# A change to a kernel

A Trainium2 kernel in Tile. Each change is traced through the code before it is run; then its result is given, and at the end why.

## The inputs

From the reference program:

~~~python
kernel_name = 'mk_sandwich_d1_jaxref_r4_36db59'
~~~

The reference program's inputs, by name, type and shape:

~~~text
L0_attn_x: float32 [8, 512, 512]
L0_attn_W_dkv: float32 [512, 128]
L0_attn_b_dkv: float32 [128]
L0_attn_W_dq: float32 [512, 128]
L0_attn_b_dq: float32 [128]
L0_attn_W_uk: float32 [128, 0]
L0_attn_b_uk: float32 [0]
L0_attn_W_uv: float32 [128, 512]
L0_attn_b_uv: float32 [512]
L0_attn_W_uq: float32 [128, 0]
L0_attn_b_uq: float32 [0]
L0_attn_W_qr: float32 [128, 512]
L0_attn_b_qr: float32 [512]
L0_attn_W_kr: float32 [512, 512]
L0_attn_b_kr: float32 [512]
L0_attn_W_o: float32 [512, 512]
L0_attn_b_o: float32 [512]
L0_ffn_SU_ug: float32 [512]
L0_ffn_SU_dp: float32 [2048]
L0_ffn_Wscale_ug: float32 [4096]
L0_ffn_Wscale_dp: float32 [512]
L0_ffn_W_up: float32 [2048, 512]
L0_ffn_W_gate: float32 [2048, 512]
L0_ffn_W_down: float32 [512, 2048]
~~~

## The kernel

This version passes the check below. Parts that the changes do not touch are left out, as marked.

~~~python
import math
from contextlib import ExitStack
import concourse.bass as bass
import concourse.tile as tile
from concourse import mybir
from concourse.bass import ds, ts
from concourse.masks import make_identity
from concourse._compat import with_exitstack
F32 = mybir.dt.float32
BF16 = mybir.dt.bfloat16
I32 = mybir.dt.int32
AF = mybir.ActivationFunctionType
ALU = mybir.AluOpType
AX = mybir.AxisListType
P = 128
NB, S, D = 8, 512, 512
DH, GH = 32, 4
NK = D // P
NT = S // P
INTER = 2048
NI = INTER // P
EPS = 1e-5
QSCALE = 1.0 / math.sqrt(DH)
C_BDKV, C_BDQ, C_BKR, C_BQR = 0, 1, 2, 6
# ... lines 25 to 45 left out
):
    nc = tc.nc
    PSUM = bass.MemoryType.PSUM
    const = ctx.enter_context(tc.tile_pool(name="const", bufs=1))
    stat = ctx.enter_context(tc.tile_pool(name="stat", bufs=12))
    dram = ctx.enter_context(tc.tile_pool(name="x1", bufs=1, space=bass.MemoryType.DRAM))
    x1d = [dram.tile([S, D], F32, name=f"x1d{b}", tag=f"x1d{b}") for b in range(NB)]
# ... lines 53 to 59 left out
    wsdp_bc = const.tile([P, D], F32, name="wsdp_bc")
    su = const.tile([P, NK, 1], F32, name="su")
    wsu = const.tile([P, NI], F32, name="wsu")
    bqs = const.tile([P, NK], F32, name="bqs")
    def scales():
        nc.vector.tensor_scalar_mul(bqs, pv[:, C_BQR : C_BQR + NK], QSCALE)
        nc.vector.tensor_scalar_mul(su[:, :, 0], pv[:, C_SU : C_SU + NK], 1.0 / math.sqrt(D))
# ... lines 67 to 70 left out
    qkv = ctx.enter_context(tc.tile_pool(name="a_qkv", bufs=2))
    xpool = ctx.enter_context(tc.tile_pool(name="a_x", bufs=1))
    xt_p = ctx.enter_context(tc.tile_pool(name="a_xt", bufs=2))
    def bn(dst, src, name):
        st = stat.tile([P, 6], F32, tag="st", name=f"st_{name}")
        nc.vector.bn_stats(out=st, in_=src)
        nc.vector.bn_aggr(out=dst, in_=st)
# ... lines 78 to 91 left out
    NP = NB // 2
# ... lines 93 to 97 left out
    wdd = dram.tile([P, NI * D], F32, name="wdd", tag="wdd")
    def room_of(u, name):
        pool, tag = (xpool, "x") if u % 3 == 0 else (xt_p, "xT")
        return pool.tile([P, NT, D], F32, tag=tag, name=name).rearrange("p t d -> p (t d)")
    def load_unit(p, i, what):
        t = room_of(units.index((p, i, what)), f"w_{p}_{i}_{what}")
        w = t.rearrange("p (s k m) -> p s k m", k=2, m=P)
        wt[p, i, what] = w
        for h in range(2):
            nc.sync.dma_start(
                out=w[:, 2 * h : 2 * h + 2].rearrange("p s k m -> p (s k) m"),
                in_=wsrc[what][:, ts(i + h * NH, P)].rearrange("(k p) m -> p k m", p=P),
# ... lines 110 to 116 left out
    rows = [(b, t) for b in range(NB) for t in range(NT)]
    room = {}
    xrow, xflat, xb = {}, {}, {}
    def in_load(j):
        b, t = rows[j]
        xrow[j] = room["xin"](f"xin_{b}_{t}")
        nc.sync.dma_start(out=xrow[j], in_=x1d[b][ts(t, P), :])
# ... lines 124 to 127 left out
    def in_shift(j):
        xr_, mv, rs = xrow[j]
        xrow[j] = xr_, rs, shift_of(mv, rs, 1, f"f{j}")
    def in_norm(j):
        xr_, rs, sh = xrow[j]
        nc.scalar.activation(xr_, xr_, AF.Identity, bias=sh[:, 0:1], scale=rs[:, 0:1])
        xrow[j] = xr_
    def in_step(j, had, n):
        if had:
            in_had(j)
            if j + 2 < n:
                in_shift(j + 2)
            return
        in_flip(j)
        if j + 3 < n:
            in_load(j + 3)
        if j + 1 < n:
            in_norm(j + 1)
        if j + 2 < n:
            in_stats(j + 2)
    def in_flip(j):
        ps = room["bank"](f"fxt_{j}").rearrange("p (k q) -> p k q", k=NK)
        for k in range(NK):
            nc.tensor.transpose(ps[:, k, :], xrow[j][:, ts(k, P)], ident)
        xflat[j] = room["flat"](f"xflat_{j}")
        nc.vector.tensor_mul(xflat[j], ps, su.to_broadcast([P, NK, P]))
    def in_had(j):
        b, t = rows[j]
        if t == 0:
            if b < 4:
                xb[b] = qkv.tile([P, NK, S], F32, tag=("kT", "qT")[b % 2], name=f"xb_{b}")
            else:
                xb[b] = home[b - 4] if b < 6 else xb[b - 6]
        ps = room["bank"](f"fxh_{j}").rearrange("p (k q) -> p k q", k=NK)
        nc.tensor.matmul(ps, lhsT=h128, rhs=xflat[j], start=True, stop=True)
# ... lines 163 to 169 left out
        d = xb[b][:, :, ts(t, P)]
# ... lines 171 to 173 left out
    def operand(p, k):
# ... lines 175 to 179 left out
        if p == 0 and k < 2:
            home.append(qkv.tile([P, NT, D], F32, tag="v", name=f"T{k + 1}"))
        if p == 0:
            o[f"T{k + 1}"] = home[k % 2][:, 2 * (k // 2) : 2 * (k // 2) + 2]
        else:
            b, half = [(0, 0), (0, 1), (1, 1), (1, 0)][k]
            o[f"T{k + 1}"] = xb[2 * p - 2 + b][:, 2 * half : 2 * half + 2]
        a, b = [(b12, b11), (b22, o.get("T1")), (b22, b12), (b21, o.get("T2"))][k]
        nc.vector.tensor_sub(o[f"T{k + 1}"], a, b)
    with ExitStack() as actx:
        wa = actx.enter_context(tc.tile_pool(name="wa", bufs=1))
        row = actx.enter_context(tc.tile_pool(name="a_row", bufs=4))
        cproj = actx.enter_context(tc.tile_pool(name="a_c", bufs=1))
        rp = actx.enter_context(tc.tile_pool(name="a_rope", bufs=3))
        pp = actx.enter_context(tc.tile_pool(name="a_p", bufs=1))
        fo = actx.enter_context(tc.tile_pool(name="a_fold", bufs=1))
        op = actx.enter_context(tc.tile_pool(name="a_o", bufs=2))
        sm = actx.enter_context(tc.tile_pool(name="a_sm", bufs=2))
        ps_s = actx.enter_context(tc.tile_pool(name="ps_s", bufs=3, space=PSUM))
        ps_o = actx.enter_context(tc.tile_pool(name="ps_o", bufs=1, space=PSUM))
        ps_f = actx.enter_context(tc.tile_pool(name="ps_f", bufs=1, space=PSUM))
        rdram = actx.enter_context(
            tc.tile_pool(name="rd", bufs=2, space=bass.MemoryType.DRAM)
        )
        actx.enter_context(tc.manual_schedule())
        xs, xr = {}, {}
        def load_x(b, by=1):
            xs[b] = xpool.tile([P, NT, D], F32, tag="x", name=f"x{b}")
            xv = x[b].rearrange("(c p) d -> p c d", p=P)
            for c in range(0, NT, by):
                nc.sync.dma_start(out=xs[b][:, c : c + by, :], in_=xv[:, c : c + by, :])
        def load_row(b, t):
            if b < NB - 1:
                xr[b, t] = row.tile([P, D], F32, tag="xr", name=f"xr_{b}_{t}", bufs=2)
            else:
                xr[b, t] = fo.tile(
                    [P, D], F32, tag="wwza"[t], name=f"xr_{b}_{t}", bufs=2 - t // 2
                )
            nc.sync.dma_start(out=xr[b, t], in_=x[b, ts(t, P), :])
        nc.vector.memset(wsdp_bc, 1.0)
        busy = ps_f.tile([P, S], F32, tag="f", name="busy")
        def keep_busy(n):
            for _ in range(n):
                nc.tensor.matmul(
                    busy[:, 0:P], lhsT=wsdp_bc[:, 0:P], rhs=wsdp_bc[:, P : 2 * P], start=True, stop=True
                )
        load_x(0)
        keep_busy(11)
        wdkv_sb = wa.tile([P, NK, P], F32, name="wdkv_sb")
        wdq_sb = wa.tile([P, NK, P], F32, name="wdq_sb")
        wkr_sb = wa.tile([P, NK, D], F32, name="wkr_sb")
        wuv_sb = wa.tile([P, D], F32, name="wuv_sb")
        wqr_sb = wa.tile([P, D], F32, name="wqr_sb")
        wo_sb = wa.tile([P, NK, D], F32, name="wo_sb")
        cs = wa.tile([P, 2, S], F32, name="cs")
        nc.sync.dma_start(out=wkr_sb, in_=wkr.rearrange("(k p) m -> p k m", p=P))
        nc.sync.dma_start(out=wdq_sb, in_=wdq.rearrange("(k p) m -> p k m", p=P))
        nc.sync.dma_start(out=wqr_sb, in_=wqr)
        nc.sync.dma_start(out=cs, in_=rope)
        ident_b = wa.tile([P, P], BF16, name="ident_b")
        ones_b = wa.tile([P, P], BF16, name="ones_b")
        ones_f = wa.tile([P, DH], F32, name="ones_f")
        bo3 = wa.tile([P, D], BF16, name="bo3")
        parts = []
        for i in range(2):
            parts.append(wa.tile([P, NT, GH, DH], BF16, name=f"parts{i}"))
        swap = [(i + DH // 2) % DH for i in range(DH)]
        xn, xT, cT, qT, kT, vv = {}, {}, {}, {}, {}, {}
        end = []
        def bank(wide, name):
            if wide or end:
                return ps_s.tile([P, 2, S], F32, tag="s", name=name)[:, 0, :]
            return ps_f.tile([P, S], F32, tag="f", name=name)
        made, small = [], []
        def out_bias_in():
            lin = row.tile([P, S], F32, tag="y", name="bo_in")
            nc.sync.dma_start(out=lin, in_=b_o.partition_broadcast(P))
# ... lines 257 to 262 left out
            made.append((lin, rep, repv))
        def out_bias():
            lin, rep, repv = made.pop()
            ps = bank(False, "ps_bo")
            for k in range(NK):
                nc.tensor.matmul(
                    ps, lhsT=repv[:, k, :], rhs=wo_sb[:, k, :], start=(k == 0), stop=(k == NK - 1)
                )
            nc.scalar.copy(rep, ps)
            small.append(lambda: nc.vector.tensor_add(lin, rep, lin))
            hi = row.tile([P, S], F32, tag="y", name="bo_hi")
            def upper_row():
                nc.vector.tensor_single_scalar(
                    hi.bitcast(I32), lin.bitcast(I32), -65536, op=ALU.bitwise_and
                )
            def keep(src, r):
                if r == 0:
                    nc.vector.tensor_scalar_mul(bo3, src, ident[:, 0:1])
                else:
                    nc.vector.scalar_tensor_tensor(
                        bo3, src, ident[:, r : r + 1], bo3, ALU.mult, ALU.add
                    )
            for r in range(2):
                small.append(upper_row)
                small.append(lambda r=r: keep(hi, r))
                small.append(lambda: nc.vector.tensor_sub(lin, lin, hi))
            small.append(lambda: keep(lin, 2))
        stats = {}
        def x_stats(b, t):
            if t == 0:
                stats[b] = stat.tile([P, NT, 2], F32, tag="mvx", name=f"mvx_{b}")
            bn(stats[b][:, t, :], xs[b][:, t, :], f"x{b}_{t}")
            if t == NT - 1:
                stats[b] = stats[b], inverse_std(stats[b], NT, f"x{b}")
# ... lines 297 to 299 left out
        def x_norm(b, t):
            rs, sh = stats[b]
            xn[b, t] = row.tile([P, D], F32, tag="xn", name=f"xn_{b}_{t}", bufs=3)
            nc.scalar.activation(
                xn[b, t], xs[b][:, t, :], AF.Identity, bias=sh[:, t : t + 1], scale=rs[:, t : t + 1]
            )
        def x_flip(b, t, wide=False):
            if t == 0:
                xT[b] = xt_p.tile([P, NK, S], F32, tag="xT", name=f"xT_{b}")
            ps = bank(wide, f"xt_{b}_{t}").rearrange("p (k q) -> p k q", k=NK)
            for k in range(NK):
                nc.tensor.transpose(ps[:, k, :], xn[b, t][:, ts(k, P)], ident)
            def leave():
                nc.scalar.copy(xT[b][:, :, ts(t, P)], ps)
            if wide:
                return leave
            leave()
        def compress(b, what, wide=False):
            w, col = {"ckv": (wdkv_sb, C_BDKV), "cq": (wdq_sb, C_BDQ)}[what]
            ps = bank(wide, f"ps_{what}_{b}")
            for k in range(NK):
                nc.tensor.matmul(
                    ps, lhsT=w[:, k, :], rhs=xT[b][:, k, :], start=(k == 0), stop=(k == NK - 1)
                )
            c = cproj.tile([P, S], F32, tag=what, name=f"{what}_{b}")
            nc.scalar.activation(c, ps, AF.Identity, bias=pv[:, col : col + 1])
            cT[b, what] = c
        def rotate(dst, ps, bias, scale, name, first=None, second=None):
            lin = rp.tile([P, S], F32, tag="lin", name=f"lin_{name}")
            nc.scalar.activation(lin, ps, AF.Identity, bias=bias, scale=scale)
            rotation(dst, lin, name, first, second)
        def rotation(dst, lin, name, first=None, second=None):
            def rest():
                rot = rp.tile([P, S], F32, tag="rot", name=f"rot_{name}", bufs=2)
                nc.vector.stream_shuffle(rot, lin, swap)
                (first or nc.gpsimd).tensor_mul(lin, lin, cs[:, 0, :])
                (second or nc.gpsimd).tensor_mul(rot, rot, cs[:, 1, :])
# ... lines 337 to 345 stand in the diff
            ps = bank(wide, f"ps_k_{b}_{g}")
            for k in range(NK):
                nc.tensor.matmul(
                    ps,
                    lhsT=wkr_sb[:, k, ts(g, P)],
                    rhs=xT[b][:, k, :],
                    start=(k == 0),
                    stop=(k == NK - 1),
                )
            rotate(
                kT[b][:, g, :], ps, pv[:, C_BKR + g : C_BKR + g + 1], 1.0, f"k{b}_{g}",
            )
        def query(b, g, wide=False):
            if g == 0:
                qT[b] = qkv.tile([P, NK, S], F32, tag="qT", name=f"qT_{b}")
            ps = bank(wide, f"ps_q_{b}_{g}")
            nc.tensor.matmul(
                ps, lhsT=wqr_sb[:, ts(g, P)], rhs=cT[b, "cq"], start=True, stop=True
            )
            rotate(
                qT[b][:, g, :], ps, bqs[:, g : g + 1], QSCALE, f"q{b}_{g}",
                *([nc.vector] * 2 if wide and b == g == 0 else []),
            )
        def value(b, t, wide=False):
            if t == 0:
                vv[b] = qkv.tile([P, NT, D], F32, tag="v", name=f"v_{b}")
            ps = bank(wide, f"ps_v_{b}_{t}")
            nc.tensor.matmul(
                ps, lhsT=cT[b, "ckv"][:, ts(t, P)], rhs=wuv_sb, start=True, stop=True
            )
            nc.scalar.copy(vv[b][:, t, :], ps)
        NF = D // 16
        folds = []
        def fold_load(n):
            w = fo.tile([P, NI, NF], F32, tag="w", name=f"fw_{n}", bufs=2)
            nc.sync.dma_start(
                out=w, in_=w_downT[:, ts(n, NF)].rearrange("(c p) m -> p c m", p=P)
            )
            folds.append((n, w))
        def fold(wide=False):
            n, w = folds.pop(0)
            ps = bank(wide, f"fd_{n}").rearrange("p (c m) -> p c m", c=NI)
            nc.tensor.matmul(ps, lhsT=h128, rhs=w, start=True, stop=True)
            z = fo.tile([P, NI, NF], F32, tag="z", name=f"fz_{n}")
            nc.scalar.copy(z, ps)
            fold_levels(n, w, z)
        def fold_levels(n, w, z):
            a = fo.tile([P, NI, NF], F32, tag="a", name=f"fa_{n}")
            def level(src, dst, h):
                sv = src.rearrange("p (a t b) n -> p a t (b n)", t=2, b=h)
                dv = dst.rearrange("p (a t b) n -> p a t (b n)", t=2, b=h)
                nc.vector.tensor_add(dv[:, :, 0, :], sv[:, :, 0, :], sv[:, :, 1, :])
                nc.vector.tensor_sub(dv[:, :, 1, :], sv[:, :, 0, :], sv[:, :, 1, :])
            def keep():
                nc.sync.dma_start(
                    out=wdd.rearrange("p (c m) -> p c m", c=NI)[:, :, ts(n, NF)], in_=w
                )
            levels.extend(
                [
                    lambda: level(z, a, 1),
                    lambda: level(a, z, 2),
                    lambda: level(z, a, 4),
                    lambda: level(a, w, 8),
                    keep,
                ]
            )
        levels = []
        HC = S // 2
        split_in_two = {}
        def half(h, ps, fn, b, what):
            cols = ts(h, HC)
            if fn is fold:
                n, w = folds[0]
                if h == 0:
                    split_in_two["z"] = fo.tile([P, NI, NF], F32, tag="z", name=f"fz_{n}")
                z = split_in_two["z"]
                blocks = ts(h, NI // 2)
                pv_ = ps.rearrange("p (c m) -> p c m", m=NF)
                nc.tensor.matmul(pv_, lhsT=h128, rhs=w[:, blocks, :], start=True, stop=True)
                def leave():
                    nc.scalar.copy(z[:, blocks, :], pv_)
                    if h == 1:
                        folds.pop(0)
                        fold_levels(n, w, z)
                return leave
            if fn is value:
                if what == h == 0:
                    vv[b] = qkv.tile([P, NT, D], F32, tag="v", name=f"v_{b}")
                nc.tensor.matmul(
# ... lines 435 to 440 stand in the diff
                w, bias = wkr_sb[:, :, ts(what, P)], pv[:, C_BKR + what : C_BKR + what + 1]
                if h == 0:
                    split_in_two["k"] = rp.tile([P, S], F32, tag="lin", name=f"lin_k{b}_{what}")
                dst = split_in_two["k"]
            else:
                w, col = {"ckv": (wdkv_sb, C_BDKV), "cq": (wdq_sb, C_BDQ)}[what]
                bias = pv[:, col : col + 1]
                if h == 0:
                    cT[b, what] = cproj.tile([P, S], F32, tag=what, name=f"{what}_{b}")
                dst = cT[b, what]
            for k in range(NK):
                nc.tensor.matmul(
                    ps, lhsT=w[:, k, :], rhs=xT[b][:, k, cols], start=k == 0, stop=k == NK - 1
                )
            def leave():
                nc.scalar.activation(dst[:, cols], ps, AF.Identity, bias=bias)
                if fn is key and h == 1:
                    rotation(kT[b][:, what, :], dst, f"k{b}_{what}")
            return leave
        brow, nms, pt, o_ps, o_sb, rec = {}, {}, {}, {}, {}, {}
        NG = NB * NK
        def row_max(n, qc):
            b, g = divmod(n, NK)
            if qc == 0:
                nms[n] = sm.tile([P, NT, GH], F32, tag="nm", name=f"nm_{n}")
            sp = [
                ps_s.tile([P, 2, S], F32, tag="s", name=f"s_{n}_{qc}_{h}") for h in range(2)
            ]
            for j in range(GH):
                rows = slice(j * DH, (j + 1) * DH)
                nc.tensor.matmul(
                    sp[j // 2][:, j % 2, :],
                    lhsT=qT[b][rows, g, ts(qc, P)],
# ... lines 474 to 495 left out
        def scores_t(n, c):
# ... lines 497 to 509 left out
            for j in range(GH):
                rows = slice(j * DH, (j + 1) * DH)
                nc.tensor.matmul(
                    sp[j // 2][:, j % 2, :],
                    lhsT=kT[b][rows, g, ts(c, P)],
                    rhs=qT[b][rows, g, :],
# ... lines 516 to 518 left out
            def weight(h):
                pt[n, c, h] = pp.tile(
                    [P, 2, S], F32, tag=f"p{c % 2}{h}", name=f"p_{n}_{c}_{h}", bufs=3 - c % 2
# ... lines 522 to 577 left out
        def divide(n):
            b, g = divmod(n, NK)
            if g == 0:
                oT[b] = op.tile([P, NK, S], F32, tag="oT", name=f"oT_{b}", bufs=1)
            nc.vector.tensor_mul(oT[b][:, g, :], o_sb[n], rec[n])
        def out_part(ps, b, qc, k):
            if k == 0:
                nc.tensor.matmul(ps, lhsT=ones_b, rhs=bo3, start=True, stop=False)
            nc.tensor.matmul(
                ps,
                lhsT=oT[b][:, k, ts(qc, P)],
# ... lines 589 to 592 left out
        def out_copy(ps, b, qc):
            ys[b, qc] = row.tile([P, D], F32, tag="y", name=f"y_{b}_{qc}")
            nc.scalar.copy(ys[b, qc], ps)
        def out_proj(b, qc):
            ps = bank(False, f"ps_y_{b}_{qc}")
# ... lines 598 to 600 left out
        def out_stats(b, qc):
# ... lines 602 to 604 left out
            if b < NB - 1:
# ... lines 606 to 609 left out
        def residual(b, qc):
            y, rs, sh = ys.pop((b, qc))
            nc.scalar.activation(y, y, AF.Identity, bias=sh[:, 0:1], scale=rs[:, 0:1])
            nc.gpsimd.tensor_add(y, xr[b, qc], y)
            ys[b, qc] = y
        def store(b, qc):
            nc.sync.dma_start(out=x1d[b][ts(qc, P), :], in_=ys.pop((b, qc)))
# ... lines 617 to 622 left out
        for t in range(NT):
            mv0.append(stat.tile([P, NT, 2], F32, tag="mvx", name=f"mvx_0_{t}"))
            bn(mv0[t][:, 0, :], xs[0][:, t, :], f"x0_{t}")
            norm0.append(inverse_std(mv0[t], 1, f"x0_{t}"))
# ... lines 627 to 630 left out
        for t in range(NT):
            xn[0, t] = row.tile([P, D], F32, tag="xn", name=f"xn_0_{t}", bufs=3)
            rs, sh = norm0[t]
            nc.scalar.activation(
                xn[0, t], xs[0][:, t, :], AF.Identity, bias=sh[:, 0:1], scale=rs[:, 0:1]
# ... lines 636 to 638 left out
            leaves.append(x_flip(0, t, True))
# ... lines 640 to 642 left out
        load_x(1, NT)
# ... lines 644 to 651 left out
        nc.vector.tensor_copy(ident_b, ident)
        for m in parts:
            nc.vector.memset(m, 0.0)
        key(0, 0, True)
        turn()
        compress(0, "cq", True)
        for t in range(NT - 1):
            x_stats(1, t)
        query(0, 0, True)
        turn()
        x_stats(1, NT - 1)
        key(0, 1, True)
        query(0, 1, True)
        turn()
        row_max(0, 0)
        row_max(0, 1)
        compress(0, "ckv", True)
        x_shift(1)
        row_max(0, 2)
        value(0, 0)
        value(0, 1, True)
        row_max(0, 3)
        for t in range(3):
            x_norm(1, t)
        key(0, 2)
        split(0)
        turn()
        row_max(1, 0)
        bias_rows(0)
        query(0, 2)
# ... lines 682 to 753 stand in the diff
        room["flat"] = lambda name: rp.tile([P, S], F32, tag="lin", name=name).rearrange(
            "p (k q) -> p k q", k=NK
        )
        room["a"] = room["flat"]
        room["z"] = lambda name: rp.tile([P, S], F32, tag="rot", name=name, bufs=2).rearrange(
            "p (k q) -> p k q", k=NK
        )
        room["bank"] = lambda name: bank(False, name)
# ... lines 762 to 771 stand in the diff
            if b > 0 and i - 2 in OUT:
                out_shift(b - 1, OUT[i - 2])
# ... lines 774 to 785 stand in the diff
            if b == NB - 1 and i == NK * NT - AHEAD + 1:
                end.append(True)
            second = scores_t(n, c)
# ... lines 789 to 802 stand in the diff
                bias_rows(n + 1)
                second()
            if c == 1 and n < NG - 1 or c == 3 and n < NG - 2:
                add_up(n, c)
            if n > NG - NK:
                if c == 1:
# ... lines 809 to 816 stand in the diff
            if u < NG * NT:
                row_max(*divmod(u, NT))
# ... lines 819 to 833 stand in the diff
            if b == NB - 2 and i == 8:
                for j in range(3):
                    in_load(j)
            elif b == NB - 2 and i == 11:
                in_stats(0)
                in_stats(1)
            elif b == NB - 2 and i == 13:
                in_shift(0)
                in_shift(1)
            elif b == NB - 2 and i == 14:
                in_norm(0)
            elif b == NB - 1 and 2 <= i < 5:
                load_unit(*units[i - 2])
            elif b == NB - 1 and 12 <= i:
# ... lines 848 to 856 stand in the diff
        weighed(NG - 1)
        b = NB - 1
        last = [
            ps_s.tile([P, 2, S], F32, tag="s", name=f"ps_y_{b}_{h}") for h in range(2)
        ]
        last = [last[qc // 2][:, qc % 2, :] for qc in range(NT)]
        while levels:
            levels.pop(0)()
        in_had(6)
        for k in range(NK):
            if k == 1:
                in_flip(7)
            elif k == 2:
                in_had(7)
                divide(NG - 2)
                sums(NG - 1, APART[NG - 1])
                divide(NG - 1)
            for qc in range(NT):
                out_part(last[qc], b, qc, k)
        for k in range(4):
            operand(0, k)
        for qc in range(NT):
            out_copy(last[qc], b, qc)
            out_stats(b, qc)
        for qc in range(NT):
            out_shift(b, qc)
        for qc in range(NT):
            y, rs, sh = ys.pop((b, qc))
            nc.vector.tensor_scalar(y, y, rs[:, 0:1], sh[:, 0:1], ALU.mult, ALU.add)
            nc.gpsimd.tensor_add(y, xr[b, qc], y)
            nc.gpsimd.dma_start(out=x1d[b][ts(qc, P), :], in_=y)
    fctx = ctx.enter_context(ExitStack())
    fctx.enter_context(tc.manual_schedule())
    fw = fctx.enter_context(tc.tile_pool(name="fw", bufs=1, reuse_waits="tile"))
    fs = fctx.enter_context(tc.tile_pool(name="fs", bufs=1, reuse_waits="tile"))
    ps_y = fctx.enter_context(tc.tile_pool(name="ps_y", bufs=1, space=PSUM, reuse_waits="tile"))
    ps_u = fctx.enter_context(tc.tile_pool(name="ps_u", bufs=4, space=PSUM, reuse_waits="tile"))
    def ubank(name):
        return ps_u.tile([P, S], F32, tag="u", name=name)
    room["xin"] = lambda name: fw.tile([P, D], F32, tag="xin", name=name, bufs=3)
# ... lines 897 to 903 left out
    def tt_tile(name):
        return fs.tile([P, 7 * P], F32, tag="tt", name=name, bufs=8)
    def pr_tile(name):
        return fs.tile([P, 2, S], F32, tag="pr", name=name, bufs=6)
# ... lines 908 to 959 left out
    psy0 = [ps_y.tile([P, D], F32, tag=f"y{t}", name=f"psy_0_{t}") for t in range(NT)]
# ... lines 961 to 963 left out
    wd_order = [f for b in range(NB - 1) for f in order_of(b)]
    wds = []
    def wd_load():
        if len(wds) < len(wd_order):
            t = fw.tile([P, D], F32, tag="wd", name=f"wd_{len(wds)}", bufs=3)
            nc.sync.dma_start(out=t, in_=wdd[:, ts(wd_order[len(wds)], D)])
            wds.append(t)
    wd_last = []
    def wd_load_last():
        n = len(wd_last)
        if n % 4 == 0:
            pool, tag = [(qkv, "kT"), (qkv, "qT"), (xt_p, "xT"), (xt_p, "xT")][n // 4]
            wd_home.append(
                xb[2 + n // 4] if n < 8 else pool.tile([P, NT, D], F32, tag=tag, name=f"wdl_{n // 4}")
            )
        wd_last.append(wd_home[-1][:, n % 4])
        nc.sync.dma_start(out=wd_last[n], in_=wdd[:, ts(order_of(NB - 1)[n], D)])
# ... lines 981 to 984 left out
    room["bank"] = ubank
    def product(p, i, what, n):
        w, rhs = wt[p, i, what], ops[p][OPERAND[n]]
        ps = ubank(f"{what}{n}_{p}_{i}")
# ... lines 989 to 994 left out
    def deep(p, i, n, gate, up, copied, place):
# ... lines 996 to 1000 left out
        def small(m):
# ... lines 1002 to 1004 left out
        if not inner:
            inner.extend(
                fs.tile([P, 2, HS], F32, tag="sig", name=f"inner{k}", bufs=4) for k in range(4)
            )
        turn = stream.index((p, i, n)) % 3
        m1, u2, m5, u3 = inner[0][:, 0], inner[0][:, 1], inner[1 + turn][:, 0], inner[1 + turn][:, 1]
        nc.scalar.copy(m1, small(1))
        nc.vector.tensor_add(gate[:, :HS], small(2), m1)
        place(1)
        nc.vector.tensor_add(u2, small(6), m1)
        nc.scalar.copy(m5, small(5))
        copied()
        place(2)
        nc.vector.tensor_add(u3, small(7), u2)
        nc.gpsimd.tensor_add(up[:, HS:], u3, m5)
        nc.vector.tensor_add(gate[:, HS:], small(3), u2)
        nc.gpsimd.tensor_add(gate[:, HS:], gate[:, HS:], m5)
        place(3)
        nc.vector.tensor_add(up[:, :HS], small(4), u3)
    gs = {}
    waiting = {b: [] for b in range(NB)}
# ... lines 1026 to 1029 left out
    def scale(b, f, c, s):
# ... lines 1031 to 1033 left out
        waiting[b].append((f, g, home, now[0]))
    def activate(s, c, f):
        nc.scalar.activation(s, c, AF.Silu, scale=pv[:, C_WSG + f : C_WSG + f + 1])
    def seven(p, i, what, filler, middle, hook):
        def use(c, b, half):
            f = i + half * NH
            if what == "g":
                gs[b, f] = fs.tile([P, S], F32, tag="sig", name=f"s_{b}_{f}", bufs=4)
                activate(gs[b, f], c, f)
            else:
                scale(b, f, c, gs.pop((b, f)))
# ... lines 1045 to 1073 left out
    def down_parts():
        b = turn_of[0]
        if b == NB - 1 or not waiting[b] or waiting[b][0][3] >= now[0]:
            return []
        f, g, home, _ = waiting[b].pop(0)
# ... lines 1079 to 1083 left out
        def part(t):
            if len(ys_) == t:
                ys_.append(ps_y.tile([P, D], F32, tag=f"y{t}", name=f"psy_{b}_{t}"))
            nc.tensor.matmul(
                ys_[t], lhsT=g[:, ts(t, P)], rhs=w, start=n == 0, stop=n == NI - 1
# ... lines 1089 to 1091 left out
            if t == NT - 1:
                free.append(home)
# ... lines 1094 to 1102 left out
    def finish(b, t, ps):
        if t == 0:
            fy[b] = fs.tile([P, NT, D], F32, tag="fy", name=f"fy_{b}")
# ... lines 1106 to 1109 left out
        mv = stat.tile([P, NT, 2], F32, tag="mvo", name=f"mvo_{b}", bufs=2)
        r, sr = [], []
        def residuals(t):
            for t in (t, t + 1):
                r.append(fs.tile([P, D], F32, tag=f"xres{t % 2}", name=f"xres_{b}_{t}"))
                nc.sync.dma_start(out=r[t], in_=x1d[b][ts(t, P), :])
        def norms(t):
            bn(mv[:, t, :], y[:, t], f"o{b}_{t}")
            if t == NT - 1:
                sr.append(inverse_std(mv, NT, f"o{b}"))
                residuals(0)
        def shift():
            sr.append(shift_of(mv, sr[0], NT, f"o{b}"))
        def close(t):
            rs, sh = sr
            nc.scalar.activation(
                y[:, t], y[:, t], AF.Identity, bias=sh[:, t : t + 1], scale=rs[:, t : t + 1]
            )
            nc.gpsimd.tensor_add(y[:, t], r[t], y[:, t])
            nc.sync.dma_start(out=out[b, ts(t, P), :], in_=y[:, t])
            if t == 1:
                residuals(2)
        for t in range(NT):
            ends.append(("vector", lambda t=t: norms(t)))
        ends.append(("vector", shift))
        for t in range(NT):
            ends.append(("scalar", lambda t=t: close(t)))
    def proceed(by=None):
        if ends and by in (None, ends[0][0]):
# ... lines 1139 to 1145 left out
    def prepare(p, i, n, at):
# ... lines 1147 to 1164 left out
        for kind in todo.get((i, n, at), ()):
            make(q, *kind)
    def make(q, kind, *which):
        if kind == "ops":
            ops[q] = {"B11": xb[2 * q][:, 0:2], "B21": xb[2 * q][:, 2:4], "B22": xb[2 * q + 1][:, 2:4]}
        elif kind == "tt":
            n, *k = which
            for k in k or range(3):
                deep_operand(q, n, k)
        elif kind == "T":
            operand(q, *which)
        else:
            deep_last(q, *which)
# ... lines 1178 to 1180 left out
    def pair(p, i, inputs):
        bA, bB = 2 * p, 2 * p + 1
        before = dict(rest_of)
# ... lines 1184 to 1189 left out
        def end(c, b, f):
            scale(b, f, c[:, 1], c[:, 0])
        def copied(n):
            if n in (1, 2, 6) and before:
                silu(*before[{1: "c22", 2: "c12", 6: "c21"}[n]])
            elif n == 5:
                silu(pr[2], bA, i)
            elif n in (7, 4):
                proceed("scalar")
            for fn in after.pop((n, 0), ()):
                fn()
        def place(n, at):
            if at in PARTS[n]:
                part()
            key = n, at
            if late and key in ((1, 2), (2, 2), (2, 3)):
                late.pop(0)()
            elif before and key in ((2, 2), (6, 3), (5, 1)):
                end(*before[{2: "c22", 6: "c12", 5: "c21"}[n]])
            elif key in ((6, 1), (6, 2)) and i > 0:
                nc.vector.tensor_add(pr[2][:, at - 1], pr[2][:, at - 1], pr[1][:, at - 1])
            elif key == (7, 1):
                end(pr[2], bA, i)
            elif key in ((1, 2), (7, 2), (4, 2)):
                proceed("vector")
            for fn in after.pop(key, ()):
                fn()
            prepare(p, i, n, at)
        after = {}
# ... lines 1219 to 1231 left out
        for n in ORDER:
            now[0] += 1
            q = stream.index((p, i, n))
# ... lines 1235 to 1245 left out
            pr[n] = new.get(n, new[1])
            deep(
                p, i, n, pr[n][:, 0], pr[n][:, 1], lambda n=n: copied(n), lambda at, n=n: place(n, at)
# ... lines 1249 to 1251 left out
            elif n == 6:
                add(6, 6, 1)
            elif n == 5:
                add(5, 5, 6)
            elif n == 7:
                add(6, 6, 7)
                add(7, 7, 5)
            elif n == 3:
                add(3, 3, 5)
            elif n == 4:
# ... lines 1262 to 1265 left out
    first = 2 * NT
    for _ in range(3):
        wd_load()
    for u, (p, i, what) in enumerate(units):
# ... lines 1270 to 1283 left out
        def middle():
            while steps:
                in_step(*steps.pop(0))
# ... lines 1287 to 1289 left out
        def hook(n):
            if sums and n != 1:
                sums.pop(0)()
            if u == 2 and n in (1, 2):
                in_stats(first + n - 1)
# ... lines 1295 to 1304 left out
            if n == 5 and len(steps) > 1:
                in_step(*steps.pop(0))
# ... lines 1307 to 1309 left out
        if u == 2:
            in_shift(first)
            in_shift(first + 1)
            in_norm(first)
        down()
    for p in range(1, NP):
        for i in range(NH):
            inputs = []
            if p + 1 < NP:
                for s in range(CUTS[i], CUTS[i + 1]):
                    inputs.append((2 * NT * (p + 1) + s // 2, s % 2, len(rows)))
# ... lines 1321 to 1324 left out
    for _ in range(8):
# ... lines 1326 to 1328 left out
    for k, (c, b, f) in rest_of.items():
        scale(b, f, c[:, 1], c[:, 0])
    b = NB - 1
    blocks = [g for _, g, _, _ in waiting[b]]
    assert order_of(b) == [f for f, _, _, _ in waiting[b]]
    def down_rows(ps, t, lo, hi):
        for n in range(lo, hi):
            nc.tensor.matmul(
                ps, lhsT=blocks[n][:, ts(t, P)], rhs=wd_last[n], start=n == 0, stop=n == NI - 1
            )
    def end_rows(ps, t, eng):
# ... lines 1340 to 1345 left out
        nc.scalar.activation(y, y, AF.Identity, bias=sh[:, 0:1], scale=rs[:, 0:1])
        eng.tensor_add(y, rest[t], y)
        nc.sync.dma_start(out=out[b, ts(t, P), :], in_=y)
# ... lines 1349 to 1351 left out
    ps = ubank("psz_0")
# ... lines 1353 to 1359 left out
    for t in range(NT):
        rest.append(fs.tile([P, D], F32, tag="sig", name=f"xres_{b}_{t}", bufs=4))
        nc.sync.dma_start(out=rest[t], in_=x1d[b][ts(t, P), :])
# ... lines 1363 to 1367 left out
        ps = following
# ... lines 1369 to 1384 left out
def kernel(**inputs):
# ... lines 1386 to 1389 left out
    at = lambda n: a["L0_attn_" + n]
    ff = lambda n: a["L0_ffn_" + n]
    packed = [at("b_dkv"), at("b_dq"), at("b_kr"), at("b_qr"), ff("SU_ug"), ff("SU_dp"), ff("Wscale_ug"), at("b_uv")]
    given = {
        "x": at("x"),
        "wdkv": at("W_dkv"),
        "wdq": at("W_dq"),
        "wkr": at("W_kr"),
        "wuv": at("W_uv"),
        "wqr": at("W_qr"),
        "wo": at("W_o"),
        "b_o": at("b_o"),
# ... lines 1402 to 1411 left out
    for name, v in given.items():
        v = np.ascontiguousarray(v)
        arrays[f"in_{name}"] = v
        args.append(
            nc.dram_tensor(f"in_{name}", v.shape, mybir.dt.from_np(v.dtype), kind="ExternalInput").ap()
        )
    args.append(nc.dram_tensor("out_0", (NB, S, D), F32, kind="ExternalOutput").ap())
# ... lines 1419 to 1422 left out
~~~

## The check

Each version is built for the chip and then run in the instruction-level simulator with its race detector on. The run must end, and the outputs must be finite and agree with the reference within bounds. A version can fail by a data race, a semaphore race, a deadlock, NaN or inf, wrong values, a read of memory that it has not written, or a refusal by the build. The simulator fills memory that was never written with NaN and refuses most reads of bytes that still belong to an earlier tile. Tile gives a tile its slot at its first write; tiles of one tag take their slots in the order in which the code first writes them, while other ready work may be reordered; a deadlock over slots is found when the kernel is built.

## Change 1, to the kernel above

~~~diff
--- before.py
+++ after.py
@@ -337,9 +337,11 @@
                 (first or nc.gpsimd).tensor_add(dst, lin, rot)
             turns.append(rest)
         turns = []
-        def turn():
+        def turn(one=False):
             while turns:
                 turns.pop(0)()
+                if one:
+                    return
         def key(b, g, wide=False):
             if g == 0:
                 kT[b] = qkv.tile([P, NK, S], F32, tag="kT", name=f"kT_{b}")
@@ -435,6 +437,22 @@
                     ps, lhsT=cT[b, "ckv"][:, ts(what, P)], rhs=wuv_sb[:, cols], start=True, stop=True
                 )
                 return lambda: nc.scalar.copy(vv[b][:, what, cols], ps)
+            if fn is query:
+                if what == h == 0:
+                    qT[b] = qkv.tile([P, NK, S], F32, tag="qT", name=f"qT_{b}")
+                if h == 0:
+                    split_in_two["q"] = rp.tile([P, S], F32, tag="lin", name=f"lin_q{b}_{what}")
+                dst = split_in_two["q"]
+                nc.tensor.matmul(
+                    ps, lhsT=wqr_sb[:, ts(what, P)], rhs=cT[b, "cq"][:, cols], start=True, stop=True
+                )
+                def leave():
+                    nc.scalar.activation(
+                        dst[:, cols], ps, AF.Identity, bias=bqs[:, what : what + 1], scale=QSCALE
+                    )
+                    if h == 1:
+                        rotation(qT[b][:, what, :], dst, f"q{b}_{what}")
+                return leave
             if fn is key:
                 if what == h == 0:
                     kT[b] = qkv.tile([P, NK, S], F32, tag="kT", name=f"kT_{b}")
@@ -682,72 +700,75 @@
         turn()
         row_max(1, 1)
         x_flip(1, 0)
-        BETWEEN = {
-            0: (x_flip, 1, 1), 1: (x_flip, 1, 2), 2: (x_flip, 1, 3), 7: (query, 1, 0),
-            8: (query, 1, 1), 9: (query, 1, 2), 10: (query, 1, 3), 13: (x_flip, 2, 0),
-        }
-        BEHIND = {7: (out_proj, -1, 0), 8: (out_proj, -1, 1), 9: (out_proj, -1, 2), 10: (out_proj, -1, 3)}
-        HALVES = {
-            15: ((value, 1, 1), (key, 1, 3)), 1: ((value, 0, 2), (compress, 1, "cq")),
-            3: ((value, 0, 3), (key, 1, 0)), 5: ((fold, 0, None), (key, 1, 1)),
-            11: ((fold, 0, None), (compress, 1, "ckv")), 13: ((value, 1, 0), (key, 1, 2)),
-        }
-        FIRST_BETWEEN = {
-            0: (x_flip, 1, 1), 1: (x_flip, 1, 2), 4: (x_flip, 1, 3), 9: (query, 1, 1),
-            12: (query, 1, 3), 13: (x_flip, 2, 0),
-        }
-        FIRST_BEHIND = {
-            0: (value, 0, 2), 1: (key, 0, 3), 2: (query, 0, 3), 3: (value, 0, 3),
-            5: (compress, 1, "cq"), 6: (key, 1, 0), 7: (query, 1, 0), 9: (key, 1, 1),
-            11: (query, 1, 2), 12: (compress, 1, "ckv"),
-        }
+        plan = {}
+        def put(b, i, place, *work):
+            if len(work) == 1 or work[1] < NB:
+                plan.setdefault((NK * NT * b + i, place), []).append(work)
+        def both(b, i, small_, large):
+            large = large if large[1] < NB else None
+            small_ = small_ if len(small_) == 1 or small_[1] < NB else None
+            if large and small_:
+                for h in range(2):
+                    put(b, i + h, "behind", halves, 0, h, small_, large)
+            elif small_:
+                put(b, i, "behind", *small_)
+        def halves(_, h, small_, large):
+            ps = bank(False, f"ps_{large[0].__name__}_{large[1]}_{large[2]}_{h}")
+            both_ = [(*small_, None, None)[:3], large]
+            for leave in [half(h, ps[:, ts(n, HC)], *which) for n, which in enumerate(both_)]:
+                leave()
+        both(0, 0, (value, 0, 2), (key, 0, 3))
+        put(0, 2, "behind", query, 0, 3)
+        put(0, 3, "behind", value, 0, 3)
+        both(0, 4, (fold,), (compress, 1, "cq"))
+        both(0, 6, (query, 1, 0), (key, 1, 0))
+        put(0, 8, "behind", out_bias)
+        both(0, 9, (query, 1, 1), (key, 1, 1))
+        put(0, 11, "beside", query, 1, 2)
+        put(0, 11, "behind", compress, 1, "ckv")
+        both(0, 12, (value, 1, 0), (key, 1, 2))
+        put(0, 14, "beside", query, 1, 3)
+        put(0, 14, "behind", key, 1, 3)
+        for t in range(3):
+            put(0, 15 + t, "beside", value, 1, t + 1)
+        both(0, 15, (fold,), (compress, 2, "cq"))
+        for t, i in enumerate((0, 1, 4)):
+            put(0, i, "between", x_flip, 1, t + 1)
+        for t, i in enumerate((9, 12, 13, 16)):
+            put(0, i, "between", x_flip, 2, t)
+        for b in range(1, NB):
+            both(b, 1, (query, b + 1, 0), (key, b + 1, 0))
+            both(b, 3, (query, b + 1, 1), (compress, b + 1, "ckv"))
+            if b < NB - 1:
+                both(b, 5, (fold,), (key, b + 1, 1))
+            for t in range(NT):
+                put(b, 7 + t, "beside", value, b + 1, t)
+                put(b, 7 + t, "behind", out_proj, b - 1, t)
+            both(b, 11, (query, b + 1, 2), (key, b + 1, 2))
+            both(b, 13, (query, b + 1, 3), (key, b + 1, 3))
+            if b < NB - 1:
+                both(b, 15, (fold,), (compress, b + 2, "cq"))
+            for t, i in enumerate((8, 9, 12, 13)):
+                put(b, i, "between", x_flip, b + 2, t)
+        put(NB - 1, 3, "behind", fold)
+        put(NB - 1, 8, "beside", fold)
         OUT = {7: 0, 8: 1, 9: 2, 10: 3}
         APART = {n: (0, 2) for n in range(NG - NK, NG - 2)}
         APART[NG - 2], APART[NG - 1] = (0, 2, 3), (0, 1, 2, 3)
-        FOLDS = [4, 10, 15, NK * NT * (NB - 1) + 2]
-        READ = [0, 7, 12]
-        READ += [NK * NT * b + i for b in range(1, NB - 1) for i in (2, 8)]
-        READ.append(NK * NT * (NB - 1) - 1)
-        TWO = (7, 8, 9, 10, 12, 15)
-        def halves(b, i):
-            for first, h in ((i, 0), ((i - 1) % (NK * NT), 1)):
-                if first not in HALVES or b == 0 and i < 13:
-                    continue
-                small_, large = HALVES[first]
-                d = -1 if first > i else 0
-                live = [
-                    (fn, b + n + d, what)
-                    for fn, n, what in (small_, large)
-                    if (b < NB - 1 if fn is fold else b + n + d < NB)
-                ]
-                if not live:
-                    return
-                if len(live) == 1:
-                    fn, *which = live[0]
-                    if h == 0:
-                        fn(*which)
-                    return
-                ps = bank(False, f"ps_{live[1][0].__name__}_{live[1][1]}_{live[1][2]}_{h}")
-                for leave in [half(h, ps[:, ts(n, HC)], *which) for n, which in enumerate(live)]:
-                    leave()
-        def piece(table, b, i, wide=False):
-            if b == 0 and table is BEHIND and i == 8:
-                out_bias()
-            pieces = table if b else FIRST_BETWEEN if table is BETWEEN else FIRST_BEHIND
-            if i in pieces:
-                fn, d, what = pieces[i]
-                if 0 <= b + d < NB:
-                    fn(b + d, what, *([True] if wide else []))
-            if table is BEHIND:
-                halves(b, i)
-            at = NK * NT * b + i
-            if at in FOLDS and (table is BETWEEN) == (i == 15 or b == NB - 1):
-                fold(wide)
-            if b == NB - 1 and (i, table is BEHIND) in ENTRY:
-                in_step(*ENTRY[i, table is BEHIND], 2 * NT)
+        READ = [1]
+        for b in range(NB - 1):
+            READ += [NK * NT * b + 12, NK * NT * (b + 1) + 2]
+        READ[-1] = NK * NT * (NB - 1)
+        READ.append(NK * NT * (NB - 1) + 4)
+        def piece(place, b, i):
+            for fn, *which in plan.get((NK * NT * b + i, place), ()):
+                fn(*which, *([True] if place == "beside" else []))
+            entry = i, {"between": False, "behind": True}.get(place)
+            if b == NB - 1 and entry in ENTRY:
+                in_step(*ENTRY[entry], 2 * NT)
         places = [
-            (0, False), (4, False), (4, True), (5, True), (6, True), (8, False), (10, False),
-            (11, True), (12, False), (12, True), (13, True), (14, True), (15, True),
+            (0, False), (1, True), (2, True), (4, False), (4, True), (5, True), (6, True),
+            (8, False), (11, True), (12, True), (13, True), (14, True), (15, True),
         ]
         ENTRY = {place: divmod(s, 2) for s, place in enumerate(places)}
         room["xin"] = lambda name: row.tile([P, D], F32, tag="xn", name=name, bufs=3)
@@ -762,10 +783,12 @@
         def early(b, i):
             if b > 0 and i - 3 in OUT:
                 residual(b - 1, OUT[i - 3])
-            if b + 2 < NB and i in (12, 14, 15):
-                x_norm(b + 2, max(i - 13, 0))
-            if i == 0 and 0 < b + 1 < NB:
-                x_norm(b + 1, 3)
+            if b + 2 < NB and i in NORMS[b > 0]:
+                x_norm(b + 2, NORMS[b > 0].index(i))
+            if b == i == 0:
+                x_norm(1, 3)
+        NORMS = [(8, 11, 12, 14), (7, 8, 9, 11)]
+        STATS = [(3, 4, 5, 6), (1, 2, 3, 5)]
         def later(b, i):
             if b > 0 and i - 1 in OUT:
                 out_stats(b - 1, OUT[i - 1])
@@ -774,12 +797,14 @@
             if b > 0 and i - 5 in OUT:
                 store(b - 1, OUT[i - 5])
             if b + 2 < NB:
-                if i == 4:
-                    load_x(b + 2, NT)
-                elif 6 <= i < 10:
-                    x_stats(b + 2, i - 6)
-                elif i == 11:
+                if b == 0 and i == 1:
+                    load_x(2, NT)
+                elif i in STATS[b > 0]:
+                    x_stats(b + 2, STATS[b > 0].index(i))
+                elif i == STATS[b > 0][-1] + 1:
                     x_shift(b + 2)
+                elif i == 14 and b + 3 < NB:
+                    load_x(b + 3, NT)
         for t in range(NG * NT):
             n, c = divmod(t, NT)
             b, i = divmod(t, NK * NT)
@@ -789,14 +814,14 @@
             ends_group = c == NT - 1 and n + 1 < NG
             if not ends_group:
                 second()
-            turn()
+            turn(True)
             if c == 0 and n > 1:
                 invert(n - 2)
             if c == 3 and n > 1:
                 divide(n - 2)
             last_steps = t + AHEAD >= NG * NT
             if last_steps:
-                piece(BETWEEN, b, i)
+                piece("between", b, i)
             if t > 0:
                 weigh(*divmod(t - 1, NT))
             if ends_group:
@@ -809,8 +834,8 @@
                     sums(n - 1, APART[n - 1])
             elif c == 2 and n > 0:
                 sums(n - 1)
-            if not last_steps and (i not in TWO or b == NB - 1):
-                piece(BETWEEN, b, i)
+            if not last_steps:
+                piece("between", b, i)
             if c == 0 and n > 0:
                 weighed(n - 1)
             u = t + AHEAD
@@ -819,15 +844,15 @@
                 if u % NT == NT - 1:
                     split(u // NT)
             early(b, i)
-            turn()
+            turn(True)
             if c == 0 and 0 < n <= NG - NK:
                 add_pairs(n - 1)
             later(b, i)
             if b == 0 and i == 6:
                 out_bias_in()
-            if levels and (c > 0 or 0 < i and b < 1):
+            if levels and (c > 0 or b == NB - 1):
                 levels.pop(0)()
-            if small:
+            elif small:
                 small.pop(0)()
             if t in READ:
                 fold_load(READ.index(t))
@@ -848,9 +873,8 @@
                 load_row(b, i - 12)
             elif b == NB - 1 and i in (8, 10):
                 combine(*units[i // 2 - 4][1:])
-            if i in TWO and b < NB - 1:
-                piece(BETWEEN, b, i, True)
-            piece(BEHIND, b, i)
+            piece("beside", b, i)
+            piece("behind", b, i)
             if n == NG - 1 and c == 2:
                 invert(NG - 2)
         weigh(NG - 1, NT - 1)
~~~

### Trace

1. Hunks in order.
 - `turn(one=False)`: may run one pending rotation instead of all (tags `lin` 3 slots, `rot` 2).
 - `half` gains `fn is query`: half-bank matmuls, a `lin` tile, and `qT[b]`.
 - Tables become `plan`, `put`, `both`, `halves`, `piece`: these move value/key/query/compress/fold/x_flip. `READ` (tag `w`, 2 slots) and `places` change.
 - `early`/`later`: x_norm, x_stats, x_shift and load_x move (tags `xn` 3, `x` 1).
 - Main loop: `turn(True)` twice, "between" always, `levels` gate changed, `if small` becomes `elif small`, and "beside"/"behind" are called at the end of the step.

2. Rotations. For b>=1, `both(b, 1, query, key)` writes `lin` halves at steps 1 and 2. Both rests are queued at the end of step 2, and the two `turn(True)` calls of step 3 drain them. Steps 3-4 queue one, drained at 5; 5-6 one, at 7; 11-12 two, at 13; 13-14 two, at 15. For b=0, the queues after 1, 2, 7, 10, 11, 13 and 14 drain one step later. At most two `lin` tiles are open. Closed by the two `turn(True)` lines.

3. AHEAD. Before the loop come row_max(0,0..3), (1,0), (1,1), so u = t+6. Group 4 is needed at t=10 and its rests run at t=8. Group 5 is needed at 14, run at 11. For b>=1 the needs are 16b+10, 16b+14, 16b+18, 16b+22, and the rests are done by 3, 7, 13, 15. Closed.

4. The query branch in `half`: SBUF operands, fp32 PSUM output, columns 0-255 of the bank; the partner uses 256-511. The query group is one start/stop matmul that finishes before the partner's start. The Trainium skill (PSUM) says a start clears bits and not data, so the query half survives until its activation. `bqs`, `QSCALE` and `cT[b,"cq"]` all exist. Legal.

5. x path. b=0: load_x(2) at 1, after x_norm(1,3) at 0; stats 3-6, shift 7, norms 8, 11, 12, 14, flips 9, 12, 13, 16. `compress(2,"cq")` half 0 at 15 reads columns 0-255, i.e. flips 0 and 1. Half 1 at 16 is "behind", after that step's "between". b>=1: norms 7, 8, 9, 11, flips 8, 9, 12, 13, compress at 15. load_x(b+3) at 14 follows every norm of b+2. Closed.

6. cproj, one slot per tag: cq of block 2 is written at 15 and query(1,3) reads at 14. ckv of block 2 is written at 19 and value(1,3) reads at 17. Later blocks: value at 7-10, next ckv in the following block's step 3. Closed.

7. Fold counts: 2 in block 0, 12 in blocks 1-6, 2 in block 7, total 16. READ has 1+14+1 = 16: 1, 12, 18, 28, 34, ..., 108, 112, 116. D/NF = 16. They agree.

8. Level pops, early. Fold 0 ends t=5 and its five entries run at 6, 7, 9, 10, 11. Fold 1 ends at t=16 and runs at 17, 18, 19, 21, 22. Fold 2 ends at 22 and runs at 23, 25, 26, 27, 29.

9. Is `small` drained before out_proj needs it? `out_bias` at t=8 "behind" queues eight closures: add, (upper, keep, sub) twice, and `keep(lin, 2)`. With `elif small`, they run only where no level runs: t=12, 13, 14, 15, 16, then 20, 24, 28. So closure 7 (`tensor_sub(lin, lin, hi)`) runs at 24 and closure 8, the last reader of `lin`, at 28.

10. Slots of tag `y` in `row` (bufs=4): `bo_in` (lin), `buv_rep` (rep, last read by closure 1), `bo_hi`, then the ys. The body's three lines 598-600 are left out, but `out_stats(b-1, OUT[i-1])` runs one step later on that y, so the copy precedes it. y_0_0 and y_0_1 take the two remaining slots at the latest. y_0_2 at t=25 needs a third, and y_0_0 is stored only at i=12, t=28. `bo_hi`'s slot frees after closure 7 at t=24, so y_0_2 could take that one if slots are chosen by freedom. y_0_3 at t=26 then still finds all four held: `lin`, y_0_0, y_0_1, y_0_2.

11. Does anything free one in time? `lin` is freed by `keep(lin, 2)` on VectorE at t=28. Before it on VectorE stands the out_stats work for y_0_3 at t=27 (i=11, i-1=10), which needs ScalarE's write of y_0_3, which waits for a slot. The store of y_0_0 (t=28) needs its residual, whose ScalarE activation is issued at t=26 in `early` (i-3=7), ahead of the "behind" copy, so it can proceed. The store goes on the sync queue at t=28.

12. Correction to step 11: if the slot comes from any free tile, the store of y_0_0 could release y_0_3, unless sync order blocks it. If slots rotate in order, y_0_1 needs `bo_in`'s slot, freed at t=28 on VectorE behind out_stats(0,1) at t=25, which reads y_0_1: a closed cycle. The region is under `manual_schedule()`, so program order per engine stands. This place is thus a likely cycle whose certainty rests on slot choice.

13. `bo3` is also read at t=23 with closure 8 pending. The missing third part is below 2^-16 relative, too small to matter.

14. Level pops, end. Block 7 pops every step. Fold 13 is at t=111 "behind": entries at 112-116. The pop at 116 runs keep 13 just before fold_load(15) at 116. Fold 14 at 115 "behind": entries 117-121. Fold 15 at 120 "beside": after keep 14 at 121 its entries run at 122, 123, 124, 125, and `keep` at 126. Tag `z`: z14 is last read at 119 and z15 written at 120, so that holds.

15. load_row(7, i-12) uses tags `"wwza"[t]`, `bufs=2 - t // 2`, on the sync queue. t=124: xr_7_0 takes w14's slot, freed by keep 14 at 121. t=125: xr_7_1 needs the other `w` slot, w15's. At 125 the pop ran only `level(a, w, 8)`; `keep`, the DMA that reads w15, comes at 126. xr_7_0 is read only after the loop, so no other slot can free.

16. Follow it: the sync queue holds xr_7_1's load, which waits for w15's release, and then the keep DMA, which is the last reader of w15. The keep cannot issue ahead of the load on the same queue. No other line pops `levels` inside the printed loop; `while levels` stands after it. Slot choice does not help, since both slots are held.

17. Other places. ENTRY keeps 13 places and ends before in_had(6). xb_0 now first writes tag `kT` at t=113, while kT[6] is last read at t=111. "beside" gives (i, None), absent from ENTRY. All close.

18. Weighing: the `w` cycle at t=125/126 is certain on program order, and the `y` cycle near t=25-28 is probable and earlier. Both end in instructions waiting for one another over tile slots, which the build should find. The small bias remainder is harmless. The forecast is a deadlock.

Verdict before the run: it deadlocks (chance of passing: 6 in 100).

### Result

The version deadlocked.

~~~text
DeadlockException: Deadlock detected!
Tile xr_0_3_1990 (needed by I-1991, InstDMACopy from kernel.py::218) is waiting for a slot of tag 'xr' of pool 'a_row' (bufs=2); all of that tag's slots are held by xr_0_1_1858, xr_0_2_1923.
Tile y_0_3_1938 (needed by I-1939, InstTensorCopy from kernel.py::613) is waiting for a slot of tag 'y' of pool 'a_row' (bufs=4); all of that tag's slots are held by bo_in_761, y_0_0_1737, y_0_1_1805, y_0_2_1873.
Tile ps_b_7_1958 (needed by I-1959, InstMatmult from kernel.py::509) is waiting for a slot of tag 'f' of pool 'ps_f' (bufs=1); all of that tag's slots are held by ps_y_0_3_1932.
If the tiles on a line above must be live at the same time, raise bufs= for their tag or give some of them another tag.
  line 1443, in kernel: with tile.TileContext(nc) as tc:
~~~

## Trying a fix

Steps 9 to 11 found it: y_0_3 waits while bo_in_761 and y_0_0 to y_0_2 hold tag `y`; xr_0_3 and ps_b_7 likely follow. The repair restores `if small:`. Step 16's `w` cycle is mended by giving xr_7_1 tag `z`, xr_7_2 the second `w`.

~~~diff
--- before.py
+++ after.py
@@ -214,5 +214,5 @@
             else:
                 xr[b, t] = fo.tile(
-                    [P, D], F32, tag="wwza"[t], name=f"xr_{b}_{t}", bufs=2 - t // 2
+                    [P, D], F32, tag="wzwa"[t], name=f"xr_{b}_{t}", bufs=2 - t % 2
                 )
             nc.sync.dma_start(out=xr[b, t], in_=x[b, ts(t, P), :])
@@ -853,5 +853,5 @@
             if levels and (c > 0 or b == NB - 1):
                 levels.pop(0)()
-            elif small:
+            if small:
                 small.pop(0)()
             if t in READ:
~~~

The eight closures now run at t=9 to 16, so the bias tiles leave tag `y` before out_proj at t=23. At t=125 xr_7_1 takes `z`, last read at 124; at 126 xr_7_2 takes `w` after that step's `keep`; at 127 `a` is free since 125. Tile sizes and slot counts stay equal. The remaining risk is a later fault hidden behind the first deadlock, perhaps in left-out lines; passing is likelier than not. Chance of passing: 77 in 100.

The patched version passed the check.

The run confirms that the two edits together pass the check; the patched version was not run on a chip. The first cures the fault: the bias tiles leave tag `y` in time. It gives up the part of the change that kept a closure out of a step with an entry of `levels`; at t=9, 10 and 11 both now run. The retagging in `load_row` was not tested alone, so the `w` cycle remains unproven by any run.

## Why change 1 failed

The rule is from the code and the message: a tag's tiles share its slots, and under `manual_schedule()` each engine keeps program order, so a write that waits for a slot also holds back what stands behind it on its engine and all that reads its tile; when the readers that would free the slot are among these, nothing can free it. The earlier kernel's plain `if small:` popped a closure in every step after `out_bias`, also beside a fold level, which ended the bias work before `out_proj`.

On a chip. The build stops while the instructions are being ordered, so no program exists and nothing reaches a chip.

The trace in hindsight. The forecast of a deadlock was right, and steps 9 to 11 decided it. Step 13 gives a wrong bound: `upper_row` truncates with `bitwise_and`, which keeps 8 significant bits each time, so the part left after two rounds is only sure to be below 2^-15 relative, not 2^-16; that does not bear on the deadlock. Step 12 left the cycle open with "unless sync order blocks it"; the missing link is the waiting load of `xr_0_3`. The slot of `xr_0_1` is freed by `residual(0, 1)`, whose activation stands at t=27 behind the blocked copy on ScalarE, and the load is likely ahead of the store of `y_0_0` on the sync queue, though the call of `load_row` is left out. The body of `out_stats`, on which step 11 rests, is mostly left out too. The result shows that `y_0_1` had a slot, so the rotating case of step 12 did not occur.

To carry over. When a change moves deferred work to later steps, as by making one work queue yield to another, recount the step at which each temporary tile's last reader runs, and compare it with the first writes of later tiles of the same tag, following every engine queue that a waiting write would block.
